# A change to a kernel

A Trainium2 kernel in raw Bass. Each change is traced through the code before it is run; then its result is given, and at the end why.

## The inputs

From the reference program:

~~~python
kernel_name = 'mk_seq_preln_d1_jaxref_r4_0067f9'
~~~

The reference program's inputs, by name, type and shape:

~~~text
L0_attn_x: float32 [2, 2048, 256]
L0_attn_in_proj_w: float32 [1024, 256]
L0_attn_conv_w: float32 [512, 1, 4]
L0_attn_conv_b: float32 [512]
L0_attn_x_proj_w: float32 [33, 512]
L0_attn_A_log: float32 [16]
L0_attn_D: float32 [512]
L0_attn_out_proj_w: float32 [256, 512]
L0_ffn_W_exp: float32 [256, 1024]
L0_ffn_b_exp: float32 [1024]
L0_ffn_up_weights: float32 [10, 512, 2, 2]
L0_ffn_up_bias: float32 [1024]
L0_ffn_down_weights: float32 [10, 512, 2, 2]
L0_ffn_W_con: float32 [1024, 256]
L0_ffn_b_con: float32 [256]
L0_ffn_down_bias: float32 [256]
~~~

## The kernel

This version passes the check below. Parts that the changes do not touch are left out, as marked.

~~~python
from contextlib import ExitStack
import concourse.bass as bass
from concourse import mybir
F32 = mybir.dt.float32
F32R = mybir.dt.float32r
PARTS = ("high", "low")
PASSES = ((0, 0), (0, 1), (1, 0))
ALU = mybir.AluOpType
ACT = mybir.ActivationFunctionType
AXIS_X = mybir.AxisListType.X
P = 128
BATCH = 2
LENGTH = 2048
DM = 256
DI = 512
NS = 16
TAPS = 4
HID = 1024
TILE = 512
TILES = LENGTH // TILE
GR = TILE // P
# ... lines 22 to 24 left out
BL = 16
NB = P // BL
HALO = TAPS - 1
XD = 1 + 2 * NS
# ... lines 29 to 35 left out
    + [("y", g, 0) for g in range(CB)] + [("out", 0, 0), ("out", 1, 0), ("in", 7, 1)]
    + [("up", j, 0) for j in range(4)] + [("y", g, 1) for g in range(CB)]
    + [("up", 4, 0), ("out", 0, 1), ("out", 1, 1)] + [("up", j, 0) for j in range(5, HB)]
    + [("up", j, 1) for j in range(HB)]
)
# ... lines 41 to 56 stand in the diff
    def value(self, k, b, n, ago=0):
        return k * self.total + (b - ago) * self.count + n
class Banks:
    def __init__(self, nc, ctx, name, tiles, order):
        self.tiles, self.order = tiles, order
        self.written = [ctx.enter_context(nc.semaphore(f"{name}{i}_written")) for i in range(len(tiles))]
        self.read = [ctx.enter_context(nc.semaphore(f"{name}{i}_read")) for i in range(len(tiles))]
# ... lines 64 to 72 left out
    def value(self, k, use, ago, of):
        name, i, b = use
        place = self.place[(name, i, (b - ago) % BATCH)]
        total = (self.products if of == "written" else self.takes)[place[0]]
        n = place[{"written": 1, "free": 2, "read": 3}[of]]
        return place[0], (k + (b - ago) // BATCH) * total + n
# ... lines 79 to 81 left out
):
    ctx = ExitStack()
    with ctx:
        def sb(name, shape, dt=F32):
            return ctx.enter_context(nc.sbuf_tensor(name, shape, dt))
        def sem(name):
            return ctx.enter_context(nc.semaphore(name))
        with ExitStack() as under:
            low_w, paths, (wexpT, mixed) = (
                [under.enter_context(nc.sbuf_tensor(f"{name}{i}", shape, F32)) for i in range(2)]
                for name, shape in (("low_w", [P, 2 * HID]), ("paths", [P, HID]), ("mixed", [P, HB, DM + 1])))
        w_up = [sb(f"w_up_{part}", [P, MB, HID], F32R) for part in PARTS]
        hid = [sb(f"hid_{part}", [P, HRING, TILE], F32R) for part in PARTS]
        w_down = [sb(f"w_down_{part}", [P, HB, DM + 1], F32R) for part in PARTS]
        w_in = [sb(f"w_in_{part}", [P, MB, 2 * DI], F32R) for part in PARTS]
        w_x = sb("w_x", [P, CB, XD])
# ... lines 98 to 103 left out
        rates = sb("rates", [P, NS])
        ident = sb("ident", [P, P])
        after = sb("after", [P, P])
        upto = sb("upto", [P, P])
        in_block = sb("in_block", [P, P])
        block_upto = sb("block_upto", [P, P])
        row_in_block = sb("row_in_block", [P, BL])
        later_in_block = sb("later_in_block", [P, BL])
        before_block = sb("before_block", [P, NB])
        restart = sb("restart", [P, GR, BL])
        ones = sb("ones", [P, P])
        minus_half = sb("minus_half", [P, GR])
        rate_before = sb("rate_before", [P, NB, NS])
        x_in = [sb(f"x_in{b}", [P, GR, DM]) for b in range(BATCH)]
        xn1 = [sb(f"xn1_{b}", [P, GR, DM]) for b in range(BATCH)]
        xnT = [sb(f"xnT_{part}", [P, MB, TILE], F32R) for part in PARTS]
        xi = sb("xi", [P, CB, HALO + TILE])
        halo = [sb(f"halo{b}", [P, CB, HALO]) for b in range(BATCH)]
        xc = [sb(f"xc{b}", [P, CB, TILE]) for b in range(BATCH)]
        z = [sb(f"z{b}", [P, CB, TILE]) for b in range(BATCH)]
        x_tok = sb("x_tok", [P, GR, DI])
        state = [sb(f"state{b}", [P, DI]) for b in range(BATCH)]
        state_end = [sb(f"state_end{b}", [NS, DI]) for b in range(BATCH)]
        xdT = sb("xdT", [P, TILE])
        xd = sb("xd", [P, GR, XD])
        soft = sb("soft", [P, 10, GR])
        delta = sb("delta", [P, GR])
        dB = sb("dB", [P, GR, NS])
        dA = sb("dA", [P, GR, SLOT])
# ... lines 133 to 140 stand in the diff
        group_decay = sb("group_decay", [P, 1])
        d_block = sb("d_block", [P, GR, BL])
        gaps = sb("gaps", [P, GR, BL])
        diag_sum = sb("diag_sum", [P, GR, BL])
        c_start = sb("c_start", [P, GR, P + SLOT])
        c_block = sb("c_block", [P, GR, NS])
        cbd_tok = sb("cbd_tok", [P, GR, NB, NS])
        b_end = sb("b_end", [P, GR, NS])
# ... lines 149 to 161 left out
        var_eps = sb("var_eps", [P, 2 * BATCH, GR])
        rstd = sb("rstd", [P, 2 * BATCH, GR])
# ... lines 164 to 170 left out
        def tile_of(name, i, b):
            return where[name].tiles[where[name].bank((name, i, b))]
        def written(eng, k, name, i, b, ago=0):
            bank, value = where[name].value(k, (name, i, b), ago, "written")
            eng.wait_ge(where[name].written[bank], value)
        def read(eng, k, name, i, b, ago=0, takes=None):
            bank, value = where[name].value(k, (name, i, b), ago, "read" if takes is None else "free")
            eng.wait_ge(where[name].read[bank], value + (takes or 0))
        def free(eng, k, name, i, b):
            bank, value = where[name].value(k, (name, i, b), 0, "free")
            eng.wait_ge(where[name].read[bank], value)
        def mark_written(ins, name, i, b):
            ins.then_inc(where[name].written[where[name].bank((name, i, b))], 1)
        def mark_read(ins, name, i, b):
            ins.then_inc(where[name].read[where[name].bank((name, i, b))], 1)
        x_loaded = [sem(f"x_loaded{b}") for b in range(BATCH)]
        out_stored = Signal(sem("out_stored"), 16)
        var1 = Signal(sem("var1"), 1)
        rstd1 = Signal(sem("rstd1"), 1)
        norm1 = Signal(sem("norm1"), GR)
        var2 = Signal(sem("var2"), 1)
        rstd2 = Signal(sem("rstd2"), 1)
# ... lines 193 to 197 left out
        xc_ready = Signal(sem("xc_ready"), CB)
        z_ready = Signal(sem("z_ready"), 1)
        abs_ready = Signal(sem("abs_ready"), 1)
        exp_ready = Signal(sem("exp_ready"), 1)
# ... lines 202 to 208 stand in the diff
        group_decay_ready = Signal(sem("group_decay_ready"), 1)
        gaps_ready = Signal(sem("gaps_ready"), 1)
        diag_gaps = Signal(sem("diag_gaps"), 1)
        diag_exp = Signal(sem("diag_exp"), 1)
        diag_times_b = Signal(sem("diag_times_b"), 1)
        diag_summed = Signal(sem("diag_summed"), 1)
        c_start_ready = Signal(sem("c_start_ready"), 1)
        c_block_ready = Signal(sem("c_block_ready"), 1)
        cbd_ready = Signal(sem("cbd_ready"), 1)
# ... lines 218 to 221 left out
        x1b_ready = Signal(sem("x1b_ready"), 1)
        hid_high = Signal(sem("hid_high"), HB)
        hid_ready = Signal(sem("hid_ready"), HB)
        down_steps = Signal(sem("down_steps"), HB - 1)
        vector_steps = Signal(sem("vector_steps"), VECTOR_STEPS // BATCH)
        by_vector = [var1, norm1, var2, norm2, convolved, abs_ready, dB_ready, delta_ready, sums_ready,
# ... lines 228 to 234 stand in the diff
        in_loaded = [sem(f"in_loaded{h}") for h in range(2)]
        w_loaded = {name: sem(f"{name}_loaded") for name in ("x_proj", "out_proj", "exp", "con")}
        conv_loaded = sem("conv_loaded")
        s_loaded = sem("s_loaded")
# ... lines 239 to 256 left out
        raw_x = b_hat[0:XD, :]
# ... lines 258 to 327 left out
        def _(sp):
            def load_first(b):
                sp.dma_start(x_in[b][:, :, :], x[b, 0:TILE, :].rearrange("(c p) d -> p c d", p=P)).then_inc(x_loaded[b], 16)
            load_first(0)
            sp.dma_start(taps[:, :, :], conv_w.rearrange("(g p) o k -> p g (o k)", p=P)).then_inc(conv_loaded, 16)
            sp.dma_start(tap_bias[:, :], conv_b.rearrange("(g p) -> p g", p=P), allow_slow_non_contiguous=True).then_inc(conv_loaded, 16)
            sp.dma_start(skip[:, :], D.rearrange("(g p) -> p g", p=P), allow_slow_non_contiguous=True).then_inc(conv_loaded, 16)
            sp.dma_start(rates[:, :], A_log.partition_broadcast(P)).then_inc(conv_loaded, 16)
            load_first(1)
            sp.dma_start(raw_x, x_proj_w).then_inc(w_loaded["x_proj"], 16)
            load_low(sp, UP, up_weights)
            sp.dma_start(up_bias_sb[:, :], up_bias.rearrange("(g p) -> p g", p=P), allow_slow_non_contiguous=True).then_inc(s_loaded, 16)
            sp.dma_start(wexpT[:, :, DM], b_exp.rearrange("(g p) -> p g", p=P), allow_slow_non_contiguous=True).then_inc(s_loaded, 16)
            for n, row in enumerate((b_con, down_bias)):
                sp.dma_start(bias_raw[:, n, :], row.partition_broadcast(P)).then_inc(s_loaded, 16)
            for i, weights in enumerate((up_weights, down_weights)):
                for s in range(HIGH):
                    sp.dma_start(high_w[i][:, s, :, :],
                                 weights[LOW + s].rearrange("(q p) o i -> p q (o i)", p=P)).then_inc(s_loaded, 16)
# ... lines 347 to 353 stand in the diff
                    .then_inc(x_loaded[b], 16)
            def store(k, b):
# ... lines 356 to 366 stand in the diff
        @block.gpsimd
        def _(pool):
            start(pool, by_pool)
            count = [0]
# ... lines 371 to 388 left out
            rstd_of(1, 0, 0, var1, rstd1)
            pool.wait_ge(masks_made, 1)
            for s in range(LOW):
                rows = 2**(s + 1)
                ins = pool.tensor_copy(perm[0:rows, s, :].rearrange("q (r w) -> q r w", w=rows),
                                       ident[0:rows, 0:rows].unsqueeze(1).to_broadcast([rows, P // rows, rows]))
# ... lines 395 to 403 left out
            blk, blk_upto = (m[:, :].rearrange(in_blocks, u=BL) for m in (in_block, block_upto))
            select(blk, ones[:, :].rearrange(in_blocks, u=BL), ALU.is_ge, 0, 1, [[-BL, NB], [0, BL]])
            select(blk, blk, ALU.is_ge, BL - 1, -1, [[BL, NB], [0, BL]])
            select(blk_upto, blk, ALU.is_ge, 0, -1, [[BL, NB], [1, BL]])
            pool.affine_select(out=before_block[:, :], in_=ones[:, 0:NB], compare_op=ALU.is_gt, fill=0.0, base=0,
                               pattern=[[BL, NB]], channel_multiplier=-1).then_inc(masks_made, 1)
            rstd_of(1, 1, 1, var1, rstd1)
            pool.memset(dA[:, :, :], 0.0)
            pool.memset(c_start[:, :, :], 0.0)
            for b in range(BATCH):
# ... lines 414 to 426 stand in the diff
                pool.tensor_tensor(bd_tok[:, :, :, :],
                                   dB[:, :, :].unsqueeze(2).to_broadcast([P, GR, NB, NS]),
                                   before_block[:, :].unsqueeze(1).unsqueeze(3).to_broadcast([P, GR, NB, NS]),
                                   ALU.mult).then_inc(bd_ready.handle, 1)
            def diagonal_gaps(k, b):
# ... lines 432 to 439 stand in the diff
                written(pool, k, "gap", 0, b, ago=1)
                pool.tensor_tensor(gap_w[:, :, :, :].rearrange("p c j n -> p c (j n)"),
                                   rate_before[:, :, :].rearrange(flat).unsqueeze(1).to_broadcast([P, GR, P]),
                                   delta[:, :].unsqueeze(2).to_broadcast([P, GR, P]), ALU.mult)\
                    .then_inc(gap_w_ready.handle, 1)
            def place_c_block(k, b):
                pool.wait_ge(c_block_ready.handle, c_block_ready.value(k, b, 1))
                written(pool, k, "cbd", 0, b, ago=1)
                pool.tensor_tensor(cbd_tok[:, :, :, :], c_block[:, :, :].unsqueeze(2).to_broadcast([P, GR, NB, NS]),
                                   in_block[:, :].rearrange("p (j u) -> p j u", u=BL)[:, :, 0:1].unsqueeze(1)
                                   .to_broadcast([P, GR, NB, NS]), ALU.mult).then_inc(cbd_ready.handle, 1)
# ... lines 451 to 457 stand in the diff
                pool.wait_ge(out_stored.handle, out_stored.value(k, b, 16, ago=1))
# ... lines 459 to 471 stand in the diff
                diagonal_gaps(k, 1)
                place_c_block(k, 1)
            def second_half(k, last=False):
                residual_with_bias(k, 0)
                diagonal_times_b(k, 1)
                rstd_of(k, 1, BATCH + 1, var2, rstd2)
                residual_with_bias(k, 1)
                if not last:
                    for b in range(BATCH):
                        rstd_of(k + 1, b, b, var1, rstd1)
            first_half(1)
            pool.wait_ge(made, len(products))
            with pool.Fori(1, TILES) as k:
                second_half(k)
                first_half(k + 1)
            second_half(TILES, last=True)
        @block.tensor
        def _(pe):
            def make(product):
# ... lines 491 to 499 left out
                elif name == "w_x":
                    pe.wait_ge(w_loaded["x_proj"], 16)
                    for g in range(CB):
                        last = pe.transpose(bank[:, g * XD:(g + 1) * XD], raw_x[:, g * P:(g + 1) * P], ident[0:XD, 0:XD])
# ... lines 504 to 568 left out
            def transposes(k, name, b, source, ready):
                for m in range(MB):
                    bank = tile_of(name, m, b)
                    free(pe, k, name, m, b)
# ... lines 573 to 576 left out
                    mark_written(last, name, m, b)
            def in_projection(k, b, e):
                bank = tile_of("in", e, b)
                free(pe, k, "in", e, b)
                if e == 0:
                    for m in range(MB):
                        read(pe, k, "ln1T", m, b)
# ... lines 584 to 586 left out
                mark_written(last, "in", e, b)
            def x_projection(k, b):
                bank = tile_of("xp", 0, b)
                free(pe, k, "xp", 0, b)
                for g in range(CB):
                    pe.wait_ge(xc_ready.handle, xc_ready.value(k, b, g + 1))
                    last = pe.matmul(bank[0:XD, :], w_x[:, g, :], xc[b][:, g, :], start=g == 0, stop=g == CB - 1)
                mark_written(last, "xp", 0, b)
            def tokens_first(k, b):
                for c in range(GR):
                    bank = tile_of("xtok", c, b)
                    free(pe, k, "xtok", c, b)
                    for g in range(CB):
                        last = pe.transpose(bank[:, g * P:(g + 1) * P], xc[b][:, g, c * P:(c + 1) * P], ident[:, :])
                    mark_written(last, "xtok", c, b)
            def xd_tokens_first(k, b):
                bank = tile_of("xdtok", 0, b)
                free(pe, k, "xdtok", 0, b)
                read(pe, k, "xp", 0, b)
                for c in range(GR):
                    last = pe.transpose(bank[:, c * P:(c + 1) * P], xdT[:, c * P:(c + 1) * P], ident[:, :])
                mark_written(last, "xdtok", 0, b)
            def step_sums(k, b):
                bank = tile_of("sums", 0, b)
                free(pe, k, "sums", 0, b)
# ... lines 612 to 615 left out
                mark_written(pe.matmul(bank[:, 16:16 + GR * BL], in_block[:, :], d_place[:, :, :].rearrange(flat),
                                       start=True, stop=True), "sums", 0, b)
            def gap_products(k, b):
                bank = tile_of("gap", 0, b)
                free(pe, k, "gap", 0, b)
                pe.wait_ge(gap_w_ready.handle, gap_w_ready.value(k, b, 1))
# ... lines 622 to 624 left out
                mark_written(last, "gap", 0, b)
            def transpose_groups(k, name, b, source, ready):
                bank = tile_of(name, 0, b)
                free(pe, k, name, 0, b)
# ... lines 629 to 631 left out
                mark_written(last, name, 0, b)
            def state_inputs(k, b):
                bank = tile_of("u", 0, b)
                free(pe, k, "u", 0, b)
                pe.wait_ge(b_end_ready.handle, b_end_ready.value(k, b, 1))
                for c in range(GR):
                    read(pe, k, "xtok", c, b)
                for c in range(GR):
# ... lines 640 to 654 stand in the diff
                read(pe, k, "bd", 0, b)
                read(pe, k, "cbd", 0, b)
                for c in range(GR):
                    last = pe.matmul(bank[:, c * P:(c + 1) * P], b_hat[:, c * P:(c + 1) * P], c_hat[:, c * P:(c + 1) * P],
                                     start=True, stop=True)
                mark_written(last, "moff", 0, b)
            def ssm_output(k, b):
                for pair in ((0, 1), (2, 3)):
                    for g in pair:
                        bank = tile_of("y", g, b)
                        free(pe, k, "y", g, b)
                        if g == 0:
                            read(pe, k, "moff", 0, b)
# ... lines 668 to 670 left out
                    for g in pair:
                        if g == 0:
                            read(pe, k, "ct", 0, b)
                            pe.wait_ge(first_state.handle, first_state.value(k, b, 1))
                            pe.wait_ge(states_ready.handle, states_ready.value(k, b, 1))
                        mark_written(pe.matmul(tile_of("y", g, b)[:, :], state[b][:, g * P:(g + 1) * P], c_startT[:, :],
                                               start=False, stop=True, skip_group_check=True), "y", g, b)
            def out_projection(k, b, h):
                bank = tile_of("out", h, b)
                free(pe, k, "out", h, b)
# ... lines 681 to 687 left out
                mark_written(last, "out", h, b)
            def up(k, b, j):
                bank = tile_of("up", j, b)
                free(pe, k, "up", j, b)
                if j == 0:
                    for m in range(MB):
                        read(pe, k, "ln2T", m, b)
# ... lines 695 to 697 left out
                mark_written(last, "up", j, b)
            def down(k, b, j):
                if j == 0:
                    free(pe, k, "down", 0, b)
# ... lines 702 to 707 left out
                if j == HB - 1:
                    mark_written(last, "down", 0, b)
                else:
                    last.then_inc(down_steps.handle, 1)
            def decayed_b(k, b):
                gap_products(k, b)
                transpose_groups(k, "bd", b, lambda c: bd_tok[:, c, :, :].rearrange(flat), bd_ready)
            def decayed_c_start(k, b):
                transpose_groups(k, "ct", b, lambda c: c_start[:, :, :].rearrange(flat)[:, c * P:(c + 1) * P], c_start_ready)
            def decayed_c_block(k, b):
                transpose_groups(k, "cbd", b, lambda c: cbd_tok[:, c, :, :].rearrange(flat), cbd_ready)
# ... lines 719 to 723 left out
            def first_half(k, beside=lambda step: None):
# ... lines 725 to 739 left out
                step_sums(k, 0)
                beside(9)
                in_projection(k, 1, 4)
                decayed_b(k, 0)
# ... lines 744 to 750 stand in the diff
                off_diagonal(k, 0)
                state_inputs(k, 0)
                beside(12)
                x_projection(k, 1)
# ... lines 755 to 765 left out
                in_projection(k, 1, 7)
                transposes(k, "ln2T", 0, xn2, norm2)
                decayed_c_start(k, 1)
                decayed_c_block(k, 1)
# ... lines 770 to 776 stand in the diff
                ffn(k, 0, 4, 5)
                out_projection(k, 1, 0)
                out_projection(k, 1, 1)
                ffn(k, 0, 5, HB)
# ... lines 781 to 794 left out
            with pe.Fori(1, TILES) as k:
                second_half(k)
                first_half(k + 1)
            second_half(TILES, last=True)
        @block.scalar
        def _(act):
# ... lines 801 to 805 left out
            def receive(product):
# ... lines 807 to 818 left out
                if name == "w_x":
                    ins = act.activation(w_x[:, :, :].rearrange(flat), bank[:, 0:CB * XD], ACT.Copy)
# ... lines 821 to 845 left out
            def take(k, name, i, b, out_ap, in_ap, last=True, **how):
# ... lines 847 to 849 left out
                if last:
                    mark_read(ins, name, i, b)
                return ins
            def high_parts(k, name, b, last_use):
                written(act, k, *last_use)
                for m in range(MB):
                    take(k, name, m, b, xnT[0][:, m, :], tile_of(name, m, b)[:, :])
# ... lines 857 to 864 left out
            def first_tap(k, b, e):
                bank = tile_of("in", e, b)
# ... lines 867 to 870 left out
                mark_read(act.activation(xc[b][:, e, :], bank[:, :], ACT.Identity, bias=tap_bias[:, e:e + 1],
                                         scale=taps[:, e, TAPS - 1:TAPS]), "in", e, b)
            def copy_z(k, b, e):
                take(k, "in", e, b, z[b][:, e - CB, :], tile_of("in", e, b)[:, :])
# ... lines 875 to 878 left out
            def silu_z(k, b):
                read(act, k, "in", 7, b)
                act.activation(z[b][:, :, :], z[b][:, :, :], ACT.Silu).then_inc(z_ready.handle, 1)
            def take_xd(k, b):
                written(act, k, "xdtok", 0, b, ago=1)
                take(k, "xp", 0, b, xdT[0:XD, :], tile_of("xp", 0, b)[0:XD, :])
            def take_x_tok(k, b, c):
                if c == 0:
                    written(act, k, "y", CB - 1, b, ago=1)
                take(k, "xtok", c, b, x_tok[:, c, :], tile_of("xtok", c, b)[:, :])
# ... lines 889 to 893 left out
            def exp_sums(k, b):
# ... lines 895 to 897 left out
                read(act, k, "u", 0, b, ago=1)
                act.activation(group_decay[:, :], group_sum[:, :], ACT.Exp).then_inc(group_decay_ready.handle, 1)
            def exp_gaps(k, b):
                written(act, k, "moff", 0, b, ago=1)
                take(k, "gap", 0, b, b_hat[:, :], tile_of("gap", 0, b)[:, :], func=ACT.Exp)
            def take_c_start(k, b):
                written(act, k, "y", CB - 1, b, ago=1)
                take(k, "ct", 0, b, c_startT[:, :], tile_of("ct", 0, b)[:, :])
            def take_c_block(k, b):
                written(act, k, "moff", 0, b, ago=1)
                take(k, "cbd", 0, b, c_hat[:, :], tile_of("cbd", 0, b)[:, :])
            def copy_first_state(k, b):
                read(act, k, "u", 0, b, ago=2)
                written(act, k, "y", CB - 1, b, ago=2)
# ... lines 912 to 918 stand in the diff
                    act.wait_ge(down_steps.handle, down_steps.value(k, b, j - HRING + 1))
                elif j == HRING - 1:
                    written(act, k, "down", 0, b, ago=1)
                else:
                    act.wait_ge(down_steps.handle, down_steps.value(k, b, HB - 1, ago=1))
                take(k, "up", j, b, hid_f32[:, j % HRING, :], tile_of("up", j, b)[:, :], func=ACT.Gelu,
                     bias=bias_up[:, j:j + 1])
                read(act, k, "up", j, b)
# ... lines 927 to 1009 left out
            act.activation(rates[:, :], rates[:, :], ACT.Exp).then_inc(rates_exp, 1)
# ... lines 1011 to 1013 left out
            with act.Fori(1, TILES) as k:
                second_half(k)
                first_half(k + 1)
            second_half(TILES, last=True)
        @block.vector
        def _(dve):
# ... lines 1020 to 1028 left out
            def norm_stats(k, b, slot, source, var, link, groups=range(GR)):
                link(group_stats(source, groups))
# ... lines 1031 to 1033 left out
                link(ins)
                dve.tensor_scalar(var_eps[:, slot, :], mean_var[:, :, 1], EPS, None, ALU.add).then_inc(var.handle, 1)
            def normalise(k, b, slot, source, target, ready, normed):
                dve.wait_ge(ready.handle, ready.value(k, b, 1))
                for c in range(GR):
                    dve.tensor_scalar(target[:, c, :], source[:, c, :], mean_var[:, c, 0:1],
                                      rstd[:, slot, c:c + 1], ALU.subtract, ALU.mult).then_inc(normed.handle, 1)
            start(dve, by_vector)
            for banks in (WIDE, SMALL, ACC):
                for handle, total in zip(banks.read, banks.takes):
# ... lines 1044 to 1050 left out
            def low_of_in(h):
                for m in range(MB):
                    low_part(("w_in", m, h), *(w_in[part][:, m, h * 512:(h + 1) * 512] for part in (1, 0)))
            def constants():
                dve.wait_ge(masks_made, 2)
                dve.wait_ge(rates_exp, 1)
                dve.tensor_reduce(row_in_block[:, :], ident[:, :].rearrange("p (j u) -> p u j", u=BL), AXIS_X, ALU.add)
                dve.tensor_tensor(m_mat[:, 0:P], block_upto[:, :], ident[:, :], ALU.subtract)
                link_setup(dve.tensor_scalar(rates[:, :], rates[:, :], -1.0, None, ALU.mult))
                dve.tensor_reduce(later_in_block[:, :], m_mat[:, 0:P].rearrange("p (j u) -> p u j", u=BL), AXIS_X, ALU.add)
                link_setup(dve.tensor_tensor(rate_before[:, :, :], before_block[:, :].unsqueeze(2).to_broadcast([P, NB, NS]),
                                       rates[:, :].unsqueeze(1).to_broadcast([P, NB, NS]), ALU.mult))
                dve.wait_ge(zeroed, 2)
            def multiply_paths(i):
                def extend(s, paths_to, low, bank, mark):
                    n = HID // 2**s if s else HID // 2
                    ins = dve.tensor_tensor(paths_to.rearrange("p (c i) -> p c i", i=2),
                                            bank.rearrange("p (c i) -> p c i", i=2),
                                            low.unsqueeze(2).to_broadcast([P, n // 2, 2]), ALU.mult)
# ... lines 1070 to 1088 left out
            def add_blocks(i, n):
                if (i, n) == (UP, 0):
                    dve.wait_ge(s_loaded, 16 * SMALL_LOADS)
                    dve.tensor_tensor(bias_out[:, :], bias_raw[:, 0, :], bias_raw[:, 1, :], ALU.add)
                stage, source, target = MIXES[i][n]
                for g, _, high, _, weight in mixing(i, stage):
# ... lines 1095 to 1097 left out
                    dve.scalar_tensor_tensor(target[:, g, :], source[:, high, :], weight, target[:, g, :],
                                             ALU.mult, ALU.add).then_inc(mixed_up[i], 1)
                if n == HIGH - 1:
                    wait_mixed(dve, i, n, HB - 1)
                if (i, n) == (UP, HIGH - 1):
                    dve.tensor_tensor(bias_up[:, :], wexpT[:, :, DM], up_bias_sb[:, :], ALU.add)
            def low_of_ffn(*chosen):
                for name, i, h in chosen:
                    if name == "w_up":
                        low_part((name, i, h), *(w_up[part][:, i, h * 512:(h + 1) * 512] for part in (1, 0)))
                    else:
                        low_part((name, i, h), *(w_down[part][:, 2 * i:2 * i + 2, 0:DM] for part in (1, 0)))
            start(dve, [vector_steps])
            def convolve(k, b, e, chosen=range(TAPS - 2, -1, -1)):
                read(dve, k, "in", e, b)
                for tap in chosen:
                    ins = dve.scalar_tensor_tensor(xc[b][:, e, :], xi[:, e, tap:tap + TILE], taps[:, e, tap:tap + 1],
                                                   xc[b][:, e, :], ALU.mult, ALU.add)
                    if tap:
                        link(ins)
                    else:
                        ins.then_inc(convolved.handle, 1)
            def low_parts(k, name, b):
                for m in range(MB):
                    read(dve, k, name, m, b, takes=1)
                    mark_read(dve.tensor_tensor(xnT[1][:, m, :], tile_of(name, m, b)[:, :],
# ... lines 1124 to 1127 left out
                    dve.tensor_tensor(hid[1][:, j % HRING, :], hid_f32[:, j % HRING, :],
                                      hid[0][:, j % HRING, :].bitcast(F32), ALU.subtract).then_inc(hid_ready.handle, 1)
            def take_x_tok(k, b, c):
                written(dve, k, "y", CB - 1, b, ago=1)
# ... lines 1132 to 1138 stand in the diff
                read(dve, k, "xdtok", 0, b)
                dve.scalar_tensor_tensor(soft[:, 0, :], xd[:, :, 0], -1.0, xd[:, :, 0], ALU.mult, ALU.max)\
                    .then_inc(abs_ready.handle, 1)
            def softplus(k, b):
                den, inv, q, sq, p, log_half, relu = (soft[:, n, :] for n in range(2, 9))
                dve.wait_ge(exp_ready.handle, exp_ready.value(k, b, 1))
                link(dve.tensor_scalar(den, soft[:, 1, :], 2.0, None, ALU.add))
                link(dve.reciprocal(inv, den))
                link(dve.tensor_tensor(q, soft[:, 1, :], inv, ALU.mult))
                link(dve.tensor_tensor(sq, q, q, ALU.mult))
                link(dve.tensor_scalar(p, sq, 1 / 13, None, ALU.mult))
                for c in ATANH:
                    link(dve.scalar_tensor_tensor(p, p, c, sq, ALU.add, ALU.mult))
                dve.tensor_scalar(relu, xd[:, :, 0], 0.0, None, ALU.max)
                link(dve.scalar_tensor_tensor(log_half, p, 1.0, q, ALU.add, ALU.mult))
                written(dve, k, "sums", 0, b, ago=1)
                dve.wait_ge(gap_w_ready.handle, gap_w_ready.value(k, b, 1, ago=1))
                link(dve.scalar_tensor_tensor(delta[:, :], log_half, 2.0, relu, ALU.mult, ALU.add))
                dve.wait_ge(diag_times_b.handle, diag_times_b.value(k, b, 1, ago=1))
                dve.tensor_tensor(dB[:, :, :], xd[:, :, 1:1 + NS], delta[:, :].unsqueeze(2).to_broadcast([P, GR, NS]),
                                  ALU.mult).then_inc(dB_ready.handle, 1)
                dve.tensor_tensor(dA[:, :, 0:NS], rates[:, :].unsqueeze(1).to_broadcast([P, GR, NS]),
                                  delta[:, :].unsqueeze(2).to_broadcast([P, GR, NS]), ALU.mult)
                dve.tensor_tensor(d_place[:, :, :], row_in_block[:, :].unsqueeze(1).to_broadcast([P, GR, BL]),
                                  delta[:, :].unsqueeze(2).to_broadcast([P, GR, BL]), ALU.mult)\
                    .then_inc(delta_ready.handle, 1)
            def take_sums(k, b):
                bank = tile_of("sums", 0, b)
# ... lines 1167 to 1169 left out
                dve.tensor_tensor(sums_A[:, :, :], bank[:, 0:3 * GR].unsqueeze(2).to_broadcast([P, 3 * GR, NS]),
                                  rates[:, :].unsqueeze(1).to_broadcast([P, 3 * GR, NS]), ALU.mult)\
                    .then_inc(sums_ready.handle, 1)
                mark_read(dve.tensor_tensor(d_block[:, :, :], bank[:, 16:16 + GR * BL].rearrange("p (c u) -> p c u", u=BL),
                                            later_in_block[:, :].unsqueeze(1).to_broadcast([P, GR, BL]), ALU.mult),
                          "sums", 0, b)
                read(dve, k, "sums", 0, b)
                dve.wait_ge(diag_gaps.handle, diag_gaps.value(k, b, 1, ago=1))
                dve.tensor_tensor_scan(gaps[:, :, :].rearrange(flat), restart[:, :, :].rearrange(flat),
                                       d_block[:, :, :].rearrange(flat), 0.0, ALU.mult, ALU.add)\
                    .then_inc(gaps_ready.handle, 1)
            def weigh(k, b):
                dve.wait_ge(decays_ready.handle, decays_ready.value(k, b, 1))
                c_tok = xd[:, :, 1 + NS:XD]
                written(dve, k, "ct", 0, b, ago=1)
                dve.tensor_tensor(c_start[:, :, 0:NS], c_tok, decays[:, 0, :, :], ALU.mult)\
                    .then_inc(c_start_ready.handle, 1)
                dve.wait_ge(cbd_ready.handle, cbd_ready.value(k, b, 1, ago=1))
                dve.tensor_tensor(c_block[:, :, :], c_tok, decays[:, 1, :, :], ALU.mult).then_inc(c_block_ready.handle, 1)
                written(dve, k, "u", 0, b, ago=1)
                dve.tensor_tensor(b_end[:, :, :], dB[:, :, :], decays[:, 2, :, :], ALU.mult)\
                    .then_inc(b_end_ready.handle, 1)
            def weigh_b(k, b):
                written(dve, k, "bd", 0, b)
                read(dve, k, "gap", 0, b)
                mark_read(dve.tensor_tensor(b_hat[:, :], b_hat[:, :], tile_of("bd", 0, b)[:, :], ALU.mult), "bd", 0, b)
            def advance_state(k, b):
                bank = tile_of("u", 0, b)
# ... lines 1198 to 1201 left out
                for c in range(GR):
                    at = SLOT * c
                    before = state_end[b][:, :] if c == 0 else state[b][at:at + NS, :]
                    to = state_end[b][:, :] if c == GR - 1 else state[b][at + SLOT:at + SLOT + NS, :]
                    ins = dve.scalar_tensor_tensor(to, before, group_decay[at:at + NS, :], bank[at:at + NS, :],
                                                   ALU.mult, ALU.add)
                    if c == GR - 1:
                        mark_read(ins, "u", 0, b)
                    elif c == GR - 2:
                        ins.then_inc(states_ready.handle, 1)
# ... lines 1212 to 1227 stand in the diff
                written(dve, k, "y", CB - 1, b, ago=1)
                link(dve.tensor_tensor(m_mat[:, :].rearrange("p (c j u) -> p c j u", j=NB, u=BL),
                                       diag_sum[:, :, :].unsqueeze(2).to_broadcast([P, GR, NB, BL]),
                                       block_upto[:, :].rearrange("p (j u) -> p j u", u=BL).unsqueeze(1)
                                       .to_broadcast([P, GR, NB, BL]), ALU.mult))
                written(dve, k, "moff", 0, b)
                mark_read(dve.tensor_tensor(m_mat[:, :], m_mat[:, :], tile_of("moff", 0, b)[:, :], ALU.add), "moff", 0, b)
            def gate(k, b, g):
# ... lines 1236 to 1239 left out
                mark_read(dve.scalar_tensor_tensor(yg[:, g, :], xc[b][:, g, :], skip[:, g:g + 1],
                                                   tile_of("y", g, b)[:, :], ALU.mult, ALU.add), "y", g, b)
                read(dve, k, "y", g, b)
                dve.tensor_tensor(yg[:, g, :], yg[:, g, :], z[b][:, g, :], ALU.mult).then_inc(gated.handle, 1)
            def first_residual(k, b, h):
                if h == 0:
                    dve.wait_ge(x1b_ready.handle, x1b_ready.value(k, b, 1, ago=1))
                written(dve, k, "out", h, b)
                mark_read(dve.tensor_tensor(x1[:, 2 * h:2 * h + 2, :],
                                            tile_of("out", h, b)[:, :].rearrange("p (c d) -> p c d", d=DM),
                                            x_in[b][:, 2 * h:2 * h + 2, :], ALU.add), "out", h, b)
                read(dve, k, "out", h, b)
                if h == 0:
                    group_stats(x1, range(2))
            def second_stats(k, b):
                norm_stats(k, b, BATCH + b, x1, var2, link, range(2, GR))
            def second_normalise(k, b):
                written(dve, k, "ln2T", MB - 1, b, ago=1)
                normalise(k, b, BATCH + b, x1, xn2, rstd2, norm2)
            def first_stats(k, b, loaded):
# ... lines 1260 to 1262 left out
                norm_stats(k + 1, b, b, x_in[b], var1, link)
            def first_normalise(k, b):
                written(dve, k, "ln1T", MB - 1, b)
                normalise(k + 1, b, b, x_in[b], xn1[b], rstd1, norm1)
            def final(k, b):
                dve.wait_ge(x1b_ready.handle, x1b_ready.value(k, b, 1))
                written(dve, k, "down", 0, b)
                mark_read(dve.tensor_tensor(x1b, acc[:, :, :], x1b, ALU.add), "down", 0, b)
            at = [None, 0]
            def link(ins):
                at[1] += 1
                ins.then_inc(vector_steps.handle, 1)
                dve.wait_ge(vector_steps.handle, vector_steps.value(at[0], 0, at[1]))
            def first_half(k, add=lambda i, n: None, weights_in_parts=lambda *products: None, multiply=lambda i: None):
# ... lines 1277 to 1284 left out
                softplus(k, 0)
                convolve(k, 1, 0)
                take_sums(k, 0)
                convolve(k, 1, 1)
# ... lines 1289 to 1297 stand in the diff
                multiply(DOWN)
                add(UP, 0)
                add(DOWN, 0)
                for g in range(CB):
                    gate(k, 0, g)
                    if g == 1:
                        add(UP, 1)
                        add(DOWN, 1)
                add(UP, 2)
# ... lines 1307 to 1309 left out
                add(DOWN, 2)
# ... lines 1311 to 1318 left out
                second_normalise(k, 0)
                weigh_b(k, 1)
                low_parts(k, "ln2T", 0)
                assert at[1] == FIRST_HALF_STEPS, at[1]
# ... lines 1323 to 1331 stand in the diff
                low_hidden(k, 0, 2, 3)
                for g in range(CB):
                    gate(k, 1, g)
                low_hidden(k, 0, 4)
# ... lines 1336 to 1343 left out
                for b in range(BATCH):
# ... lines 1345 to 1354 left out
                assert last or at[1] == VECTOR_STEPS, at[1]
            def norm_of_first(b):
                dve.wait_ge(x_loaded[b], 16)
                norm_stats(1, b, b, x_in[b], var1, link_setup)
                normalise(1, b, b, x_in[b], xn1[b], rstd1, norm1)
# ... lines 1360 to 1367 left out
            with dve.Fori(1, TILES) as k:
                second_half(k)
                first_half(k + 1)
            second_half(TILES, last=True)
# ... lines 1372 to 1374 left out
_OUT = ((BATCH, LENGTH, DM), "float32")
def kernel(**inputs):
# ... lines 1377 to 1382 left out
    for name in _INS:
        a = _np.ascontiguousarray(inputs[name])
        arrays[f"in_{name}_dram"] = a
        args.append(nc.dram_tensor(f"in_{name}_dram", a.shape, _mybir.dt.from_np(a.dtype), kind="ExternalInput").ap())
    shape, dtype = _OUT
    args.append(nc.dram_tensor("out_dram", shape, _mybir.dt.from_np(_np.dtype(dtype)), kind="ExternalOutput").ap())
# ... lines 1389 to 1391 left out
~~~

## The check

Each version is built for the chip and then run in the instruction-level simulator with its race detector on. The run must end, and the outputs must be finite and agree with the reference within bounds. A version can fail by a data race, a semaphore race, a deadlock, NaN or inf, wrong values, a read of memory that it has not written, or a refusal by the build. The simulator fills memory that was never written with NaN and refuses most reads of bytes that still belong to an earlier tile. The race detector takes semaphore waits and drains, with what follows from them, as order. Queue order serves between TensorE's matmuls and transposes, except in the row-tile case below; on another engine it does not order a compute instruction's write after an earlier compute instruction's read, whatever the distance. It also counts as data races, when nothing orders them, two engines on one PSUM bank and 32-partition quadrant, reads included; two matmuls from different row tiles of one tiling mode into one bank and quadrant; and two Pool instructions in which different Q7 cores both read or both write the same 16 partitions, the cores being counted from each operand's start partition. A wait on an engine's compute instruction covers its earlier compute instructions. Most reads of SBUF or PSUM bytes last written under another tensor's name are refused, padding included.

## Change 1, to the kernel above

~~~diff
--- before.py
+++ after.py
@@ -41,16 +41,16 @@
 SMALL_ORDER = (
     [("ln1T", m, b) for b in range(BATCH) for m in range(MB)]
     + [("xtok", c, 0) for c in range(GR)] + [(name, 0, 0) for name in ("xdtok", "sums", "gap", "bd")]
-    + [("ct", 0, 0), ("cb", 0, 0), ("cb", 1, 0)] + [(name, 0, 0) for name in ("cbd", "moff", "u")]
+    + [(name, 0, 0) for name in ("ct", "cbd", "moff", "u")]
     + [("xtok", c, 1) for c in range(GR)] + [(name, 0, 1) for name in ("xdtok", "sums", "gap", "bd")]
     + [("ln2T", m, 0) for m in range(MB)]
-    + [("ct", 0, 1), ("cbd", 0, 1), ("u", 0, 1), ("cb", 0, 1), ("cb", 1, 1), ("moff", 0, 1)]
+    + [("ct", 0, 1), ("cbd", 0, 1), ("u", 0, 1), ("moff", 0, 1)]
     + [("ln2T", m, 1) for m in range(MB)]
 )
 TAKES = {"ln1T": 2, "ln2T": 2}
 RING = 3
 HRING = 2
-FIRST_HALF_STEPS, VECTOR_STEPS = 45, 54
+FIRST_HALF_STEPS, VECTOR_STEPS = 46, 56
 class Signal:
     def __init__(self, handle, count):
         self.handle, self.count, self.total = handle, count, BATCH * count
@@ -133,8 +133,9 @@
         d_place = sb("d_place", [P, GR, BL])
         gap_w = sb("gap_w", [P, GR, NB, NS])
         bd_tok = sb("bd_tok", [P, GR, NB, NS])
-        c_place = sb("c_place", [P, GR, NS, BL])
-        diag = sb("diag", [P, GR, NS, BL])
+        c_near = sb("c_near", [P, BL, GR, NS])
+        c_dram = [nc.dram_tensor(f"c_of_tokens{b}", [P, GR, NS], F32).ap() for b in range(BATCH)]
+        diag = sb("diag", [P, GR, BL, NS])
         sums_A = sb("sums_A", [P, 3 * GR, NS])
         decays = sb("decays", [P, 3, GR, NS])
         group_sum = sb("group_sum", [P, 1])
@@ -202,7 +203,8 @@
         dB_ready = Signal(sem("dB_ready"), 1)
         delta_ready = Signal(sem("delta_ready"), 1)
         gap_w_ready = Signal(sem("gap_w_ready"), 1)
-        c_placed = Signal(sem("c_placed"), 1)
+        c_out = Signal(sem("c_out"), 16)
+        c_spread = Signal(sem("c_spread"), 16)
         bd_ready = Signal(sem("bd_ready"), 1)
         sums_ready = Signal(sem("sums_ready"), 1)
         decays_ready = Signal(sem("decays_ready"), 1)
@@ -228,7 +230,7 @@
                      gaps_ready, diag_summed, c_start_ready, c_block_ready, b_end_ready, states_ready, gated, hid_ready]
         by_scalar = [halo_moved, xi_copied, xc_ready, z_ready, exp_ready, decays_ready, group_decay_ready, diag_exp,
                      first_state, halo_saved, hid_high]
-        by_pool = [rstd1, rstd2, c_placed, gap_w_ready, bd_ready, diag_gaps, cbd_ready, diag_times_b, x1b_ready]
+        by_pool = [rstd1, rstd2, gap_w_ready, bd_ready, diag_gaps, cbd_ready, diag_times_b, x1b_ready]
         def start(eng, signals):
             for s in signals:
                 eng.sem_inc(s.handle, s.total)
@@ -347,7 +349,16 @@
             load_low(sp, DOWN, down_weights)
             sp.wait_ge(made, number[("low", DOWN, 1)] + 1)
             sp.dma_start(raw_con, W_con.rearrange("(g p) d -> p g d", p=P)).then_inc(w_loaded["con"], 16)
-            start(sp, [out_stored])
+            start(sp, [out_stored, c_out, c_spread])
+            def spread_c(k, b):
+                read(sp, k, "xdtok", 0, b)
+                sp.wait_ge(c_spread.handle, c_spread.value(k, b, 16, ago=2))
+                sp.dma_start(c_dram[b], xd[:, :, 1 + NS:XD]).then_inc(c_out.handle, 16)
+                sp.wait_ge(c_out.handle, c_out.value(k, b, 16))
+                sp.wait_ge(diag_summed.handle, diag_summed.value(k, b, 1, ago=1))
+                sp.dma_start(c_near[:, :, :, :].rearrange("p u c n -> p (u c n)"),
+                             c_dram[b].rearrange("(j u) c n -> j (u c n)", u=BL).unsqueeze(1)
+                             .to_broadcast([NB, BL, BL * GR * NS])).then_inc(c_spread.handle, 16)
             def load(k, b):
                 read(sp, k, "out", 1, b)
                 sp.dma_start(x_in[b][:, :, :], x[b, bass.ds(k * TILE, TILE), :].rearrange("(c p) d -> p c d", p=P))\
@@ -356,11 +367,15 @@
                 read(sp, k, "down", 0, b)
                 sp.dma_start(out[b, bass.ds((k - 1) * TILE, TILE), :].rearrange("(c p) d -> p c d", p=P),
                              x1b).then_inc(out_stored.handle, 16)
+            for b in range(BATCH):
+                spread_c(1, b)
             with sp.Fori(1, TILES) as k:
                 for b in range(BATCH):
                     load(k, b)
                 for b in range(BATCH):
                     store(k, b)
+                for b in range(BATCH):
+                    spread_c(k + 1, b)
             for b in range(BATCH):
                 store(TILES, b)
             sp.wait_ge(out_stored.handle, out_stored.value(TILES, 1, 16))
@@ -414,13 +429,6 @@
                 pool.memset(state[b][:, :], 0.0)
                 ins = pool.memset(state_end[b][:, :], 0.0)
             ins.then_inc(zeroed, 1)
-            def place_c(k, b):
-                read(pool, k, "xdtok", 0, b)
-                written(pool, k, "cb", 1, b, ago=1)
-                pool.tensor_tensor(c_place[:, :, :, :],
-                                   xd[:, :, 1 + NS:XD].unsqueeze(3).to_broadcast([P, GR, NS, BL]),
-                                   row_in_block[:, :].unsqueeze(1).unsqueeze(1).to_broadcast([P, GR, NS, BL]),
-                                   ALU.mult).then_inc(c_placed.handle, 1)
             def mask_b(k, b):
                 pool.wait_ge(dB_ready.handle, dB_ready.value(k, b, 1))
                 written(pool, k, "bd", 0, b, ago=1)
@@ -432,8 +440,8 @@
                 pool.wait_ge(gaps_ready.handle, gaps_ready.value(k, b, 1))
                 pool.wait_ge(diag_summed.handle, diag_summed.value(k, b, 1, ago=1))
                 pool.tensor_tensor(diag[:, :, :, :],
-                                   gaps[:, :, :].unsqueeze(2).to_broadcast([P, GR, NS, BL]),
-                                   rates[:, :].unsqueeze(1).unsqueeze(3).to_broadcast([P, GR, NS, BL]),
+                                   gaps[:, :, :].unsqueeze(3).to_broadcast([P, GR, BL, NS]),
+                                   rates[:, :].unsqueeze(1).unsqueeze(1).to_broadcast([P, GR, BL, NS]),
                                    ALU.mult).then_inc(diag_gaps.handle, 1)
             def weigh_gaps(k, b):
                 pool.wait_ge(dB_ready.handle, dB_ready.value(k, b, 1))
@@ -451,7 +459,7 @@
             def diagonal_times_b(k, b):
                 pool.wait_ge(diag_exp.handle, diag_exp.value(k, b, 1))
                 pool.tensor_tensor(diag[:, :, :, :], diag[:, :, :, :],
-                                   dB[:, :, :].unsqueeze(3).to_broadcast([P, GR, NS, BL]), ALU.mult)\
+                                   dB[:, :, :].unsqueeze(2).to_broadcast([P, GR, BL, NS]), ALU.mult)\
                     .then_inc(diag_times_b.handle, 1)
             def residual_with_bias(k, b):
                 read(pool, k, "out", 1, b)
@@ -459,13 +467,11 @@
                 pool.tensor_tensor(x1b, x1[:, :, :], bias_out[:, :].unsqueeze(1).to_broadcast([P, GR, DM]),
                                    ALU.add).then_inc(x1b_ready.handle, 1)
             def first_half(k):
-                place_c(k, 0)
                 weigh_gaps(k, 0)
                 mask_b(k, 0)
                 diagonal_gaps(k, 0)
                 place_c_block(k, 0)
                 diagonal_times_b(k, 0)
-                place_c(k, 1)
                 weigh_gaps(k, 1)
                 mask_b(k, 1)
                 rstd_of(k, 0, BATCH, var2, rstd2)
@@ -640,15 +646,6 @@
                     last = pe.matmul(bank[SLOT * c:SLOT * c + NS, :], b_end[:, c, :], x_tok[:, c, :],
                                      start=True, stop=True)
                 mark_written(last, "u", 0, b)
-            def spread_c(k, b):
-                for h in range(2):
-                    bank = tile_of("cb", h, b)
-                    free(pe, k, "cb", h, b)
-                    if h == 0:
-                        pe.wait_ge(c_placed.handle, c_placed.value(k, b, 1))
-                    mark_written(pe.matmul(bank[:, :], in_block[:, :],
-                                           c_place[:, 2 * h:2 * h + 2, :, :].rearrange("p c n u -> p (c n u)"),
-                                           start=True, stop=True), "cb", h, b)
             def off_diagonal(k, b):
                 bank = tile_of("moff", 0, b)
                 free(pe, k, "moff", 0, b)
@@ -744,7 +741,6 @@
                 beside(10)
                 in_projection(k, 1, 5)
                 decayed_c_start(k, 0)
-                spread_c(k, 0)
                 beside(11)
                 decayed_c_block(k, 0)
                 in_projection(k, 1, 6)
@@ -770,7 +766,6 @@
                 state_inputs(k, 1)
             def second_half(k, last=False):
                 ffn(k, 0, 0, 2)
-                spread_c(k, 1)
                 off_diagonal(k, 1)
                 ffn(k, 0, 2, 4)
                 ssm_output(k, 1)
@@ -912,7 +907,7 @@
                 act.activation(state[b][0:NS, :], state_end[b][:, :], ACT.Copy).then_inc(first_state.handle, 1)
             def exp_diagonal(k, b):
                 act.wait_ge(diag_gaps.handle, diag_gaps.value(k, b, 1))
-                whole = diag[:, :, :, :].rearrange("p c n u -> p (c n u)")
+                whole = diag[:, :, :, :].rearrange("p c u n -> p (c u n)")
                 act.activation(whole, whole, ACT.Exp).then_inc(diag_exp.handle, 1)
             def gelu(k, b, j):
                 if j >= HRING:
@@ -1132,7 +1127,7 @@
                 written(dve, k, "xtok", c, b)
                 mark_read(dve.tensor_copy(x_tok[:, c, :], tile_of("xtok", c, b)[:, :]), "xtok", c, b)
             def take_xd(k, b):
-                dve.wait_ge(c_placed.handle, c_placed.value(k, b, 1, ago=1))
+                dve.wait_ge(c_out.handle, c_out.value(k, b, 16, ago=1))
                 written(dve, k, "xdtok", 0, b)
                 mark_read(dve.tensor_copy(xd[:, :, :], tile_of("xdtok", 0, b)[:, :]
                                           .rearrange("p (c w) -> p c w", w=P)[:, :, 0:XD]), "xdtok", 0, b)
@@ -1212,16 +1207,13 @@
                         dve.wait_ge(states_ready.handle, states_ready.value(k, b, 1))
                     else:
                         link(ins)
-            def diagonal_times_c(k, b, h):
-                if h == 0:
-                    dve.wait_ge(diag_times_b.handle, diag_times_b.value(k, b, 1))
-                written(dve, k, "cb", h, b)
-                part = diag[:, 2 * h:2 * h + 2, :, :].rearrange("p c n u -> p (c n u)")
-                mark_read(dve.tensor_tensor(part, part, tile_of("cb", h, b)[:, :], ALU.mult), "cb", h, b)
+            def diagonal_times_c(k, b):
+                dve.wait_ge(diag_times_b.handle, diag_times_b.value(k, b, 1))
+                dve.wait_ge(c_spread.handle, c_spread.value(k, b, 16))
+                link(dve.tensor_tensor(diag[:, :, :, :], diag[:, :, :, :], c_near[:, :, :, :].rearrange("p u c n -> p c u n"),
+                                       ALU.mult))
             def sum_diagonal(k, b):
-                for h in range(2):
-                    read(dve, k, "cb", h, b)
-                dve.tensor_reduce(diag_sum[:, :, :], diag[:, :, :, :].rearrange("p c n u -> p c u n"), AXIS_X, ALU.add)\
+                dve.tensor_reduce(diag_sum[:, :, :], diag[:, :, :, :], AXIS_X, ALU.add)\
                     .then_inc(diag_summed.handle, 1)
                 dve.wait_ge(diag_summed.handle, diag_summed.value(k, b, 1))
             def assemble(k, b):
@@ -1289,9 +1281,8 @@
                 weigh(k, 0)
                 weigh_b(k, 0)
                 convolve(k, 1, 2)
-                diagonal_times_c(k, 0, 0)
-                diagonal_times_c(k, 0, 1)
                 convolve(k, 1, 3)
+                diagonal_times_c(k, 0)
                 sum_diagonal(k, 0)
                 assemble(k, 0)
                 advance_state(k, 0)
@@ -1323,9 +1314,8 @@
             def second_half(k, last=False):
                 at[:] = [k, FIRST_HALF_STEPS]
                 advance_state(k, 1)
-                diagonal_times_c(k, 1, 0)
                 low_hidden(k, 0, 0)
-                diagonal_times_c(k, 1, 1)
+                diagonal_times_c(k, 1)
                 sum_diagonal(k, 1)
                 low_hidden(k, 0, 1)
                 assemble(k, 1)
~~~

### Trace

1. Hunks in order.
 - `SMALL_ORDER` loses the four `cb` tiles. Step counts go 45→46 and 54→56.
 - `c_place` becomes `c_near` [P,BL,GR,NS]. Two DRAM tensors `c_dram[b]` are added, and `diag` changes to c,u,n order.
 - Signal `c_placed` becomes `c_out` and `c_spread`, 16 each. `by_pool` loses `c_placed`.
 - SP starts three signals, gains `spread_c`, and calls it before the loop and at the end of each trip.
 - Pool loses `place_c`. `diagonal_gaps` and `diagonal_times_b` are re-broadcast.
 - PE loses `spread_c` and both its calls. ACT renames the axes of `whole`.
 - DVE `take_xd` waits on `c_out`. `diagonal_times_c` becomes one SBUF operation with a link, and `sum_diagonal` reduces the last axis. The call order changes in both halves.

2. Space. `c_place` held 4·16·16·4 = 4096 bytes per partition, and `c_near` holds 16·4·16·4 = 4096. `diag` keeps its size. SBUF does not grow.

3. Meaning of the new data. Partition p = 16j+v of `c_near` receives tokens 16j..16j+15 of block j, laid out u,c,n, from `c_dram[b].rearrange("(j u) c n -> j (u c n)", u=BL)` broadcast 16 times. The old matmul of `in_block` with `c_place` gave C of row u in the same block to every partition of that block, so the values agree. The product uses `c_near` viewed as p c u n against `diag` p c u n, and the reduction runs over n. Destination [128,1024] and source [8,16,1024] hold 131072 elements each. The partition is dim 0 on the SBUF side. Whether the builder wants equal ranks is not stated by the printed lines.

4. Values of `c_out`. SP's `start` adds 32. `value(1,0,16)` = 48, `value(1,1,16)` = 64, `value(2,0,16)` = 80, and the last, `value(4,1,16)`, = 160. Could two DMAs be in flight on it? `sp.wait_ge(c_out.handle, ...)` follows each store, so no. The Trainium skill's DMA page says only the full 16 means the data landed; each wait uses the full 16.

5. Values of `c_spread`. The start is 32, and the first wait with ago=2 asks 16. Spread b is issued after `diag_summed` of b-1. DVE reaches that after its own wait on the b-1 spread, so one DMA is in flight at a time and `c_near` has no WAR or WAW race. The ago=2 wait protects `c_dram[b]` from being rewritten before its earlier reading DMA is done.

6. `xd`. Removed with `place_c`: its waits on `xdtok` and on `cb`. The DMA that now reads `xd` waits on `xdtok`, and the next overwrite waits on `c_out.value(k, b, 16, ago=1)`. DVE's own reads follow in its stream with links. Pool's remaining reads of `rates` and `row_in_block` descendants follow `dB_ready` and `gaps_ready`, both from DVE after `constants()`.

7. Links. `diagonal_times_c` adds one link per half, giving 46 in the first half and one more in the second: 45+1 and 54+2. 56//2 = 28 is whole. The reduction after the product is closed by that link.

8. PSUM order. PE for b=0 issues ct, cbd, moff, u. For b=1 it issues ct and cbd, then u, then moff in the second half. Both match the new list. The bank assignment lines are left out.

9. Can SP reach `spread_c(1, 0)` in time? SP's queue before it reads `sp.wait_ge(made, number[("low", DOWN, 1)] + 1)`, then the load of `raw_con`, then `start(sp, [out_stored, c_out, c_spread])`. Before the change, what followed the wait was needed only late: `out_stored` is awaited by Pool in `residual_with_bias` of the second half. Now DVE's first `take_xd(1, 0)` waits for `c_out` at 32-16+16 = 32, which is zero until `start` runs.

10. What must happen for `made` to reach that number? The `DOWN` low products are consumed by `multiply_paths(DOWN)`: `extend` multiplies `bank` by `low` on DVE and takes a `mark`. In DVE's `first_half`, `multiply(DOWN)` stands after `diagonal_times_c(k, 0)`, `sum_diagonal`, `assemble` and `advance_state`. `take_xd(k, 0)` comes before `softplus(k, 0)`, earlier still. DVE therefore stops at `take_xd(1, 0)` with `c_out` at 0, or, had the start been earlier, at `c_spread.value(1, 0, 16)` = 48.

11. The cycle. DVE waits for SP's start of `c_out`. SP waits for `made` of ("low", DOWN, 1). That product goes through the DVE work of `multiply(DOWN)`, which lies behind the stopped `take_xd`. The Trainium skill's PSUM page describes the VectorE queue as strict FIFO, so DVE cannot skip ahead. In the old text `c_placed` was started by Pool, which did not stand behind `made` before `first_half(1)`; its `pool.wait_ge(made, len(products))` comes after.

12. What is unseen: the lines that increment `made` and the body of `multiply_paths` after `extend`. If PE increments `made` on making, and the banks are free without DVE, SP could pass without `multiply(DOWN)`. Against that, the `bank` operand and the `mark` argument in `extend` show DVE holding and releasing these products. Each `extend` also covers up to 512 columns, a whole 2 KiB bank, so PE cannot run far ahead through all stages.

13. Later trips. `spread_c(k + 1, 0)` follows `store(k, 1)`, which waits on `down` of (k,1), done in DVE's second half before `first_half(k + 1)`. `spread_c(k + 1, 1)` needs `diag_summed` of (k+1,0), inside that first half, and `load(k + 1)` comes next. No cycle arises there.

14. Weighing. Races, values and space close on printed lines. The unmatched ranks of the spreading DMA are a small open risk for the build. The heavier finding is the setup: SP carries a wait on weight preparation in front of signals that DVE now needs before it does that preparation. If that dependency runs through `multiply(DOWN)`, the stop is certain on every schedule. The forecast is a hang in the first half of the first tile.

Verdict before the run: it deadlocks (chance of passing: 30 in 100).

### Result

The version deadlocked.

~~~text
DeadlockException: Deadlock detected!
simulate(): machine quiescent with 6 timeline(s) still parked — deadlock:
  Core 0: ACT waits for DVE, DVE waits for SP, SP waits for PE, PE waits for ACT.
  The program has branches, so an instruction said to be still to come may never run.
  Core 0: ACT is stuck at I-2401 (Activation, kernel.py:888): abs_ready (Sem129) is 2 and must be >= 3. DVE I-3241 (TensorScalarPtr, kernel.py:1135) would add 1, but comes 2 instructions after I-3238, where DVE is stuck; 3 more instructions would add to it.
  Core 0: DVE is stuck at I-3238 (EventSemaphore, just before kernel.py:1132): c_out (Sem134) is 0 and must be >= 32. SP I-100 (EventSemaphore, just before kernel.py:356) would add 32, but comes 2 instructions after I-98, where SP is stuck; 4 more instructions would add to it.
  Core 0: SP is stuck at I-98 (DMACopy, kernel.py:351): made (Sem172) is 13 and must be >= 29. PE I-614 (Matmult, kernel.py:527) would add 1, but comes 1 instruction after I-613, where PE is stuck; 23 more instructions would add to it.
  Core 0: PE is stuck at I-613 (EventSemaphore, just before kernel.py:527): taken1 (Sem174) is 5 and must be >= 6. ACT I-2423 (Activation, kernel.py:821) would add 1, but comes 14 instructions after I-2401, where ACT is stuck; 12 more instructions would add to it.
  Core 0: PL is stuck at I-253 (EventSemaphore, just before kernel.py:449): dB_ready (Sem131) is 2 and must be >= 3. DVE I-3291 (TensorTensor, kernel.py:1153) would add 1, but comes 30 instructions after I-3238, where DVE is stuck; 3 more instructions would add to it.
~~~

## Trying a fix

Steps 9 and 11 found it: DVE wants `c_out` 32 and has 0; SP waits for `made` 29 at 13. The message gives the return leg as PE's `taken1`, then ACT's `abs_ready`. The repair needs the starts and `spread_c(1, 0)` before that wait, `spread_c(1, 1)` after.

~~~diff
--- before.py
+++ after.py
@@ -348,6 +348,4 @@
                                  weights[LOW + s].rearrange("(q p) o i -> p q (o i)", p=P)).then_inc(s_loaded, 16)
             load_low(sp, DOWN, down_weights)
-            sp.wait_ge(made, number[("low", DOWN, 1)] + 1)
-            sp.dma_start(raw_con, W_con.rearrange("(g p) d -> p g d", p=P)).then_inc(w_loaded["con"], 16)
             start(sp, [out_stored, c_out, c_spread])
             def spread_c(k, b):
@@ -368,6 +366,8 @@
                 sp.dma_start(out[b, bass.ds((k - 1) * TILE, TILE), :].rearrange("(c p) d -> p c d", p=P),
                              x1b).then_inc(out_stored.handle, 16)
-            for b in range(BATCH):
-                spread_c(1, b)
+            spread_c(1, 0)
+            sp.wait_ge(made, number[("low", DOWN, 1)] + 1)
+            sp.dma_start(raw_con, W_con.rearrange("(g p) d -> p g d", p=P)).then_inc(w_loaded["con"], 16)
+            spread_c(1, 1)
             with sp.Fori(1, TILES) as k:
                 for b in range(BATCH):
~~~

`take_xd(1, 0)` finds 32 from the start; `spread_c(1, 0)` then needs only its `xdtok` read and brings `c_out` to 48 and `c_spread` to 48, so DVE reaches `multiply(DOWN)`. `spread_c(1, 1)` is needed only in the second half, after `made` can reach 29. The risk is a second fault in later code never reached, such as the spreading DMA's unequal ranks or the new bank order. Chance of passing: 77 in 100.

The patched version passed the check.

The run confirms that the reordered SP queue ends the deadlock; the patched version was not run on a chip. It cures the fault and keeps the whole change. The message shows only that the start of `c_out` must come ahead of the `made` wait; that `spread_c(1, 0)` must come ahead too and `spread_c(1, 1)` after rests on left-out lines, and no other order was run. In SP's queue the `raw_con` load now stands behind the `xdtok` read and the `c_out` store. The forecast's "needed only in the second half" is too narrow: `take_xd(2, 0)`, in the next first half, also needs `c_out` 64 from `spread_c(1, 1)`.

## Why change 1 failed

The rule comes from the code and the message: an engine stopped at a wait issues nothing behind it, its starting increments included. Before the change, Pool's `start(pool, by_pool)` at the head of its stream protected these lines, because it stood ahead of Pool's own `made` wait. The code's waits would hang a chip as well; the Trainium skill's hang page lists unsatisfiable semaphore waits as a cause. Not run there.

The trace in hindsight. The verdict was right, and steps 9 to 11 found the blocked start on SP. One link is not borne out: step 11's "That product goes through the DVE work of `multiply(DOWN)`", with step 12's support from `bank` and `mark`, rested on left-out lines. The run stops PE earlier, on `taken1`. Whether `multiply(DOWN)` is needed as well is not printed. The counts 48, 64, 80, 160 and 32 recompute correctly. The open doubt on unequal DMA ranks in step 3 closes: the build took it, and the patched version keeps that copy and passes. Step 8's bank assignment remains on left-out lines.

To carry over. When a signal moves to another engine, check what that engine's queue waits for before its starting increment and before each later one, and follow each such wait through every engine back to the consumer that needs the increment.
